# A change to a kernel

A Trainium2 kernel in raw Bass. Each change is traced through the code before it is run; then its result is given, and at the end why.

## The inputs

From the reference program:

~~~python
kernel_name = 'mk_cond_resid_d4_seqx_r2_8cd747'
~~~

The reference program's inputs, by name, type and shape:

~~~text
x: float32 [8, 512, 512]
cond_1024: float32 [8, 512]
mask_Bx1x1xS_ff0: float32 [8, 1, 1, 512]
L0_cond_w_W: float32 [1024, 1024]
L0_cond_w_b: float32 [1024]
L0_cond_wx_W: float32 [512, 512]
L0_cond_wx_b: float32 [512]
L0_cond_wh_W: float32 [512, 512]
L0_cond_wh_b: float32 [512]
L1_cond_Wx: float32 [512, 512]
L1_cond_Wh: float32 [512, 512]
L1_cond_b: float32 [512]
L2_cond_Wx: float32 [512, 512]
L2_cond_Wh: float32 [512, 512]
L2_cond_b: float32 [512]
L3_cond_c_attn_w: float32 [512, 1536]
L3_cond_c_attn_b: float32 [1536]
L3_cond_c_proj_w: float32 [512, 512]
L3_cond_c_proj_b: float32 [512]
L3_cond_uk_w: float32 [512, 512]
L3_cond_uk_b: float32 [512]
L3_cond_uv_w: float32 [512, 512]
L3_cond_uv_b: float32 [512]
~~~

## The kernel

This version passes the check below. Parts that the changes do not touch are left out, as marked.

~~~python
from contextlib import ExitStack
import concourse.bass as bass
from concourse import mybir
F32 = mybir.dt.float32
ALU = mybir.AluOpType
ACT = mybir.ActivationFunctionType
AX = mybir.AxisListType
P = 128
B, T, D = 8, 512, 512
KC = D // P
CH = 16
NCH = T // CH
N = CH * B
ROUNDS = NCH + 4
G0 = 3 * KC
XW = G0 + KC
SLOTS = 2
BIAS_ROWS = [("w_b", 8), ("wh_b", 4), ("wx_b", 4), ("b1", 4), ("b2", 4),
             ("qkv_b", 12), ("proj_b", 4), ("uk_b", 4), ("uv_b", 4)]
BIAS_AT = {}
_at = 0
for _name, _n in BIAS_ROWS:
    BIAS_AT[_name] = _at
    _at += _n
NBIAS = _at
def fills_of(m):
    out = []
    if -1 <= m < NCH - 1:
        out += [(0, g) for g in range(G0)]
    if 0 <= m - 1 < NCH:
        out += [(1, g) for g in range(KC)]
    if 0 <= m - 3 < NCH:
        out += [(2, g) for g in range(KC)]
    return out
def plan(m):
    fills = fills_of(m)
    n = len(fills)
    by_step = [fills[n * s // CH:n * (s + 1) // CH] for s in range(CH)]
    chunk_ops = [[] for _ in range(CH)]
    if m < NCH - 1:
        chunk_ops[0].append(("stage", 0, m + 1))
    at = 1
    for layer, c in ((1, m - 1), (2, m - 3)):
        if 0 <= c < NCH:
            chunk_ops[at].append(("add", layer - 1, c))
            chunk_ops[at + 1].append(("stage", layer, c))
        at += 2
    if 0 <= m - 5 < NCH:
        chunk_ops[at].append(("add", 2, m - 5))
    layers = [l for l, c in ((0, m - 2), (1, m - 4)) if 0 <= c < NCH]
    return {"scan0": 0 <= m < NCH, "scan12": layers, "fills": by_step, "chunk_ops": chunk_ops}
class Mem:
    pass
def clear_signals(nc, mem):
    nc.all_engine_barrier(sems_to_clear=mem.sem_range)
def scan_rounds(nc, mem, sems, first, times):
    plans = [plan(first), plan(first + 1)]
    steps = [(u, t) for u in range(2) for t in range(CH)]
    S = len(steps)
    if times > 1:
        with nc.Fori(0, times) as i:
            scan_block(nc, mem, sems, plans, steps, S, first, i)
            clear_signals(nc, mem)
    else:
        scan_block(nc, mem, sems, plans, steps, S, first, None)
        clear_signals(nc, mem)
def scan_block(nc, mem, sems, plans, steps, S, first, i):
    s = sems
    X, stage, h0, h12, xw0, xw12 = mem.X, mem.stage, mem.h0, mem.h12, mem.xw0, mem.xw12
    def counts(per_step):
        out = [0]
        for u, t in steps:
            out.append(out[-1] + per_step(u, t))
        return out
    n0 = counts(lambda u, t: int(plans[u]["scan0"]))
    n12 = counts(lambda u, t: int(bool(plans[u]["scan12"])))
    nfill = counts(lambda u, t: len(plans[u]["fills"][t]))
    nchunk = counts(lambda u, t: len(plans[u]["chunk_ops"][t]))
    staged = {}
    q = 0
    for u, t in steps:
        for kind, layer, c in plans[u]["chunk_ops"][t]:
            q += 1
            if kind == "stage":
                staged[u, layer] = q
    last_fill = {}
    q = 0
    for u, t in steps:
        for layer, g in plans[u]["fills"][t]:
            q += 1
            last_fill[u, layer] = q
    half = nfill[CH]
    def before(u, t):
        return (u, t - 1) if t else (1 - u, CH - 1)
    with nc.Block(no_gpsimd_drain=True) as block:
        @block.tensor
        def _(pe):
            def main0(n, u, t):
                if n0[n]:
                    pe.wait_ge(s.h0_new, n0[n])
                us, ts = before(u, t)
                for k in range(KC):
                    for j in range(KC):
                        mm = pe.matmul(mem.ps0[32 * j:32 * j + B, 0:G0 // KC * P],
                                       h0[:, us, k, ts, :], mem.wh0[:, k, j, :],
                                       start=(k == 0), stop=(k == KC - 1))
                mm.then_inc(s.main0_done, 1)
            def main12(n, u, t, ks):
                if n12[n] and ks[0] == 0:
                    pe.wait_ge(s.h12_new, n12[n])
                us, ts = before(u, t)
                for k in ks:
                    for l in plans[u]["scan12"]:
                        for j in range(2):
                            at = 32 * (2 * l + j)
                            mm = pe.matmul(mem.ps12[at:at + B, 0:2 * P],
                                           h12[:, us, l, k, ts, :],
                                           mem.wh12[:, l, k, 2 * P * j:2 * P * (j + 1)],
                                           start=(k == 0), stop=(k == KC - 1))
                if ks[-1] == KC - 1:
                    mm.then_inc(s.main12_done, 1)
            fill = 0
            for n, (u, t) in enumerate(steps):
                p = plans[u]
                if p["scan0"]:
                    main0(n, u, t)
                if p["scan12"]:
                    main12(n, u, t, (0, 1))
                if p["scan0"]:
                    pe.wait_ge(s.rows0_copied, n0[n] + 1)
                    for g in range(G0 // KC):
                        mm = pe.transpose(mem.tp0[:, g * P:(g + 1) * P],
                                          mem.rows0[:, g * P:(g + 1) * P], mem.ident[:, :])
                    mm.then_inc(s.turned0, 1)
                if p["scan12"]:
                    main12(n, u, t, (2, 3))
                for layer, g in p["fills"][t]:
                    pe.wait_ge(s.chunk_op, staged[u, layer])
                    if fill >= 2:
                        pe.wait_ge(s.fill_kept, fill - 1)
                    w = mem.wx[layer]
                    for k in range(KC):
                        mm = pe.matmul(mem.fillps[fill % 2][:, 0:N], w[:, k, g * P:(g + 1) * P],
                                       stage[layer][:, k, :], start=(k == 0), stop=(k == KC - 1))
                    mm.then_inc(s.fill_done, 1)
                    fill += 1
                if p["scan12"]:
                    pe.wait_ge(s.rows12_copied, n12[n] + 1)
                    for g in range(2):
                        mm = pe.transpose(mem.tp12[:, g * P:(g + 1) * P],
                                          mem.rows12[:, g * P:(g + 1) * P], mem.ident[:, :])
                    mm.then_inc(s.turned12, 1)
        @block.scalar
        def _(act):
            def tanh12(n, u, t):
                act.wait_ge(s.pre12, n12[n] + 1)
                ls = plans[u]["scan12"]
                l0, l1 = 2 * ls[0], 2 * ls[-1] + 2
                nc.scalar.activation(
                    h12[:, u, :, :, t, :].rearrange("p l (j g) b -> p g (l j) b", g=2)[:, :, l0:l1, :],
                    mem.sum12[:, :, l0:l1, :], ACT.Tanh).then_inc(s.h12_new, 1)
            for n, (u, t) in enumerate(steps):
                p = plans[u]
                if n:
                    v, w = steps[n - 1]
                    if plans[v]["scan12"]:
                        tanh12(n - 1, v, w)
                if n == CH and p["scan12"] and nchunk[CH]:
                    act.wait_ge(s.chunk_op, nchunk[CH])
                if p["scan0"]:
                    act.wait_ge(s.main0_done, n0[n] + 1)
                    nc.scalar.copy(mem.rows0[:, :], mem.ps0[:, 0:G0 // KC * P]).then_inc(s.rows0_copied, 1)
                    act.wait_ge(s.pre0, n0[n] + 1)
                    nc.scalar.activation(mem.gates0[:, :, :], mem.pre0[:, 0:2 * KC, :],
                                         ACT.Sigmoid).then_inc(s.gates0, 1)
                    act.wait_ge(s.memory0, n0[n] + 1)
                    nc.scalar.activation(mem.tanh0[:, :, :], mem.mem0[:, :, :],
                                         ACT.Tanh).then_inc(s.tanh0, 1)
                if p["scan12"]:
                    act.wait_ge(s.main12_done, n12[n] + 1)
                    nc.scalar.copy(mem.rows12[:, :], mem.ps12[:, 0:2 * P]).then_inc(s.rows12_copied, 1)
            u, t = steps[-1]
            if plans[u]["scan12"]:
                tanh12(S - 1, u, t)
        @block.vector
        def _(dve):
            kept = [0]
            def pre12(n, u, t):
                ls = plans[u]["scan12"]
                l0, l1 = 2 * ls[0], 2 * ls[-1] + 2
                dve.wait_ge(s.turned12, n12[n] + 1)
                nc.vector.tensor_tensor(
                    mem.sum12[:, :, l0:l1, :],
                    mem.tp12[:, 0:2 * P].rearrange("p (g j c) -> p g j c", g=2, j=4)[:, :, l0:l1, 0:B],
                    xw12[:, u, :, :, t, :].rearrange("p l (j g) b -> p g (l j) b", g=2)[:, :, l0:l1, :],
                    ALU.add).then_inc(s.pre12, 1)
            def keep_fills(u, t):
                for layer, g in plans[u]["fills"][t]:
                    kept[0] += 1
                    dve.wait_ge(s.fill_done, kept[0])
                    if layer == 0:
                        at = g if g < 2 * KC else g + KC
                        dst = xw0[:, 1 - u, at, :, :]
                        bias = BIAS_AT["w_b"] + g if g < 2 * KC else BIAS_AT["wx_b"] + g - 2 * KC
                    else:
                        dst = xw12[:, 1 - u, layer - 1, g, :, :]
                        bias = BIAS_AT[f"b{layer}"] + g
                    nc.vector.tensor_scalar(
                        dst, mem.fillps[(kept[0] - 1) % 2][:, 0:N].rearrange("p (t b) -> p t b", b=B),
                        mem.biasT[:, bias:bias + 1], None, ALU.add).then_inc(s.fill_kept, 1)
            for n, (u, t) in enumerate(steps):
                p = plans[u]
                if n:
                    v, w = steps[n - 1]
                    if plans[v]["scan12"]:
                        pre12(n - 1, v, w)
                    keep_fills(v, w)
                if n == CH and half:
                    dve.wait_ge(s.fill_kept, half)
                if p["scan0"]:
                    dve.wait_ge(s.turned0, n0[n] + 1)
                    nc.vector.tensor_tensor(
                        mem.pre0[:, :, :],
                        mem.tp0[:, 0:G0 // KC * P].rearrange("p (g c) -> p g c", c=32)[:, :, 0:B],
                        xw0[:, u, 0:G0, t, :], ALU.add).then_inc(s.pre0, 1)
                    dve.wait_ge(s.gates0, n0[n] + 1)
                    nc.vector.tensor_tensor(mem.gated0[:, :, :], mem.gates0[:, 0:KC, :],
                                            mem.pre0[:, 2 * KC:G0, :], ALU.mult).then_inc(s.gated0, 1)
                    dve.wait_ge(s.gated0, n0[n] + 1)
                    nc.vector.tensor_tensor(mem.mem0[:, :, :], mem.gated0[:, :, :],
                                            xw0[:, u, G0:XW, t, :], ALU.add).then_inc(s.memory0, 1)
                    dve.wait_ge(s.tanh0, n0[n] + 1)
                    dve.wait_ge(s.blend0, 2 * n0[n] + 2)
                    nc.vector.tensor_tensor(mem.fresh0[:, :, :], mem.keep0[:, :, :],
                                            mem.tanh0[:, :, :], ALU.mult).then_inc(s.fresh0, 1)
                    dve.wait_ge(s.fresh0, n0[n] + 1)
                    nc.vector.tensor_tensor(h0[:, u, :, t, :], mem.fresh0[:, :, :],
                                            mem.held0[:, :, :], ALU.add).then_inc(s.h0_new, 1)
            u, t = steps[-1]
            if plans[u]["scan12"]:
                pre12(S - 1, u, t)
            keep_fills(u, t)
        @block.gpsimd
        def _(pool):
            def x_chunk(c):
                if i is None:
                    return X[:, :, :, c * CH:(c + 1) * CH]
                return X[:, :, :, bass.ds(i * (2 * CH) + c * CH, CH)]
            done = 0
            for n, (u, t) in enumerate(steps):
                p = plans[u]
                for kind, layer, c in p["chunk_ops"][t]:
                    if kind == "stage":
                        if done:
                            pool.wait_ge(s.chunk_op, done)
                        if u and (0, layer) in last_fill:
                            pool.wait_ge(s.fill_done, last_fill[0, layer])
                        nc.gpsimd.tensor_copy(
                            stage[layer][:, :, :].rearrange("p k (t b) -> p k b t", b=B),
                            x_chunk(c)).then_inc(s.chunk_op, 1)
                    else:
                        if u:
                            if layer == 0:
                                pool.wait_ge(s.h0_new, n0[CH])
                            else:
                                pool.wait_ge(s.h12_new, n12[CH])
                        ring = h0[:, 1 - u, :, :, :] if layer == 0 else h12[:, 1 - u, layer - 1, :, :, :]
                        nc.gpsimd.tensor_tensor(x_chunk(c), x_chunk(c),
                                                ring.rearrange("p k t b -> p k b t"),
                                                ALU.add).then_inc(s.chunk_op, 1)
                    done += 1
                if p["scan0"]:
                    us, ts = before(u, t)
                    if n0[n]:
                        pool.wait_ge(s.h0_new, n0[n])
                    pool.wait_ge(s.gates0, n0[n] + 1)
                    nc.gpsimd.tensor_scalar(mem.keep0[:, :, :], mem.gates0[:, KC:2 * KC, :],
                                            -1.0, 1.0, ALU.mult, ALU.add).then_inc(s.blend0, 1)
                    nc.gpsimd.tensor_tensor(mem.held0[:, :, :], mem.gates0[:, KC:2 * KC, :],
                                            h0[:, us, :, ts, :], ALU.mult).then_inc(s.blend0, 1)
def add_last_chunk(nc, mem):
    with nc.Block(no_gpsimd_drain=True) as block:
        @block.gpsimd
        def _(pool):
            last = mem.X[:, :, :, T - CH:T]
            nc.gpsimd.tensor_tensor(last, last,
                                    mem.h12[:, (NCH - 1) % 2, 1, :, :, :].rearrange("p k t b -> p k b t"), ALU.add)
def setup(nc, mem, sems, a):
    s = sems
    NT = T // P
    tiles = [(b, tc) for b in range(B) for tc in range(NT)]
    loads = []
    for k in range(KC):
        rows = slice(k * P, (k + 1) * P)
        hrows = slice(D + k * P, D + (k + 1) * P)
        for g, src in enumerate((a["w_W"][hrows, 0:D], a["w_W"][hrows, D:2 * D], a["wh_W"][rows, :])):
            loads.append((mem.wh0[:, k, :, g * P:(g + 1) * P], src.rearrange("p (j c) -> p j c", c=P)))
        loads.append((mem.wx[0][:, k, 0:2 * D], a["w_W"][rows, :]))
# ... lines 299 to 304 left out
    XR = 4
    with nc.Block(no_gpsimd_drain=True) as block:
        @block.sync
        def _(sp):
            sp.dma_start(mem.cond_rows[0:B, :], a["cond"]).then_inc(s.small_in, 16)
            for name, n in BIAS_ROWS:
                at = BIAS_AT[name]
                sp.dma_start(mem.bias_rows[at:at + n, :],
                             a[names[name]].rearrange("(r c) -> r c", c=P)).then_inc(s.small_in, 16)
            for q, (b, tc) in enumerate(tiles):
                if q >= XR:
                    sp.wait_ge(s.x_turned, q - XR + 1)
                sp.dma_start(mem.xrows[:, q % XR, :],
                             a["x"][b, tc * P:(tc + 1) * P, :]).then_inc(s.x_in[q % XR], 16)
        @block.scalar
        def _(act):
            for dst, src in loads:
                act.dma_start(dst, src).then_inc(s.weights_in, 16)
            for q, (b, tc) in enumerate(tiles):
                if q % 2:
                    act.wait_ge(s.x_turned, q + 1)
                    nc.scalar.copy(mem.X[:, :, b, tc * P:(tc + 1) * P],
                                   mem.xps[q % 2][:, :].rearrange("p (k t) -> p k t", k=KC)).then_inc(s.x_kept1, 1)
            act.wait_ge(s.weights_in, 16 * len(loads))
        @block.gpsimd
        def _(pool):
            nc.gpsimd.memset(mem.ident[:, :], 0.0).then_inc(s.ident, 1)
            pool.wait_ge(s.ident, 1)
            nc.gpsimd.affine_select(out=mem.ident[:, :], in_=mem.ident[:, :], compare_op=ALU.not_equal,
                                    fill=1.0, base=0, pattern=[[-1, P]],
                                    channel_multiplier=1).then_inc(s.ident, 1)
            nc.gpsimd.memset(mem.xw0[:, :, G0 - KC:G0, :, :], 0.0).then_inc(s.zeroed, 1)
            pool.wait_ge(s.x_kept0, len(tiles) // 2)
            pool.wait_ge(s.x_kept1, len(tiles) // 2)
            nc.gpsimd.tensor_copy(mem.stage[0][:, :, :].rearrange("p k (t b) -> p k b t", b=B),
                                  mem.X[:, :, :, 0:CH]).then_inc(s.chunk_op, 1)
        @block.tensor
        def _(pe):
            pe.wait_ge(s.ident, 2)
            pe.wait_ge(s.small_in, 16 * (1 + len(BIAS_ROWS)))
            for k in range(KC):
                pe.transpose(mem.fillps[0][:, B * k:B * (k + 1)],
                             mem.cond_rows[0:B, k * P:(k + 1) * P], mem.ident[0:B, 0:B])
            pe.transpose(mem.fillps[1][:, 0:NBIAS], mem.bias_rows[0:NBIAS, :],
                         mem.ident[0:NBIAS, 0:NBIAS]).then_inc(s.small_turned, 1)
            for q in range(len(tiles)):
                pe.wait_ge(s.x_in[q % XR], 16 * (q // XR + 1))
                if q >= 2:
                    pe.wait_ge(s.x_kept0 if q % 2 == 0 else s.x_kept1, q // 2)
                for k in range(KC):
                    mm = pe.transpose(mem.xps[q % 2][:, k * P:(k + 1) * P],
                                      mem.xrows[:, q % XR, k * P:(k + 1) * P], mem.ident[:, :])
                mm.then_inc(s.x_turned, 1)
            pe.wait_ge(s.weights_in, 16 * len(loads))
            pe.wait_ge(s.chunk_op, 1)
            pe.wait_ge(s.small_kept, 1)
            for f, (layer, g) in enumerate(fills_of(-1)):
                if f >= 2:
                    pe.wait_ge(s.fill_kept, f - 1)
                for k in range(KC):
                    mm = pe.matmul(mem.fillps[f % 2][:, 0:N], mem.wx[0][:, k, g * P:(g + 1) * P],
                                   mem.stage[0][:, k, :], start=(k == 0), stop=(k == KC - 1))
                mm.then_inc(s.fill_done, 1)
        @block.vector
        def _(dve):
            nc.vector.memset(mem.ps0[:, :], 0.0)
            nc.vector.memset(mem.ps12[:, :], 0.0)
            dve.wait_ge(s.small_turned, 1)
            nc.vector.tensor_copy(mem.biasT[:, :], mem.fillps[1][:, 0:NBIAS]).then_inc(s.bias_kept, 1)
            cond = mem.fillps[0][:, 0:B * KC].rearrange("p (k b) -> p k b", b=B)
            nc.vector.tensor_copy(mem.h0[:, 1, :, CH - 1, :], cond)
            nc.vector.tensor_copy(mem.h12[:, 1, 0, :, CH - 1, :], cond)
            nc.vector.tensor_copy(mem.h12[:, 1, 1, :, CH - 1, :], cond)
            nc.vector.tensor_copy(mem.condT[:, :, :], cond).then_inc(s.small_kept, 1)
            dve.wait_ge(s.bias_kept, 1)
            dve.wait_ge(s.zeroed, 1)
            for slot in range(SLOTS):
                for g in range(KC):
                    at = BIAS_AT["wh_b"] + g
                    addend = mem.xw0[:, slot, G0 - KC + g, :, :]
                    nc.vector.tensor_scalar(addend, addend, mem.biasT[:, at:at + 1], None, ALU.add)
            for q, (b, tc) in enumerate(tiles):
                if q % 2 == 0:
                    dve.wait_ge(s.x_turned, q + 1)
                    nc.vector.tensor_copy(mem.X[:, :, b, tc * P:(tc + 1) * P],
                                          mem.xps[q % 2][:, :].rearrange("p (k t) -> p k t", k=KC)).then_inc(s.x_kept0, 1)
            for f, (layer, g) in enumerate(fills_of(-1)):
                dve.wait_ge(s.fill_done, f + 1)
                at = g if g < 2 * KC else g + KC
                bias = BIAS_AT["w_b"] + g if g < 2 * KC else BIAS_AT["wx_b"] + g - 2 * KC
                nc.vector.tensor_scalar(mem.xw0[:, 0, at, :, :],
                                        mem.fillps[f % 2][:, 0:N].rearrange("p (t b) -> p t b", b=B),
                                        mem.biasT[:, bias:bias + 1], None, ALU.add).then_inc(s.fill_kept, 1)
HG = 4
HPG = 4
HD = P // HPG
QC = T // P
UNITS = HG * QC
RING = 3
LAG = 2
PER_TURN = [4, 2, 1, 1]
TURNS = [HPG // n + 1 for n in PER_TURN]
EXTRAS = 2
FAR = 32
MASK_OUT = -10000.0
FAR_DOWN = -1.0e30
LOWEST = -3.0e38
TRI = [0, P, 3 * P, 6 * P, 10 * P]
def attention_setup(nc, mem, sems, a):
    s = sems
    uk_rows, uv_rows = mem.probsT[:, 0, :, :], mem.probsT[:, 1, :, :]
    ukT, uvT = mem.probsT[:, 2, :, :], mem.probsT[:, 3, :, :]
    turns = [(rows, dst, o, k) for rows, dst in ((uk_rows, ukT), (uv_rows, uvT)) for k in range(KC) for o in range(KC)]
    NTURN = len(turns) // KC
    with nc.Block(no_gpsimd_drain=True) as block:
        @block.sync
        def _(sp):
            sp.dma_start(uk_rows, a["uk_w"].rearrange("(o p) n -> p o n", p=P)).then_inc(s.image_in, 16)
            sp.dma_start(uv_rows, a["uv_w"].rearrange("(o p) n -> p o n", p=P)).then_inc(s.image_in, 16)
            sp.dma_start(mem.row_biases[0:1, 0, :],
                         a["qkv_b"][2 * D:3 * D].rearrange("(o n) -> o n", o=1)).then_inc(s.small_in, 16)
            sp.dma_start(mem.row_biases[0:1, 1, :],
                         a["proj_b"].rearrange("(o n) -> o n", o=1)).then_inc(s.small_in, 16)
            sp.dma_start(mem.w_qkv[:, :, :], a["qkv_w"].rearrange("(k p) n -> p k n", p=P)).then_inc(s.weights_in, 16)
            sp.dma_start(mem.w_proj[:, :, :], a["proj_w"].rearrange("(k p) n -> p k n", p=P)).then_inc(s.weights_in, 16)
            sp.wait_ge(s.weights_in, 32)
        @block.gpsimd
        def _(pool):
            nc.gpsimd.memset(mem.ones[:, :], 1.0).then_inc(s.ident, 1)
            nc.gpsimd.memset(mem.drop_masked[:, :], 0.0).then_inc(s.zeroed, 1)
            nc.gpsimd.memset(mem.drop_kept[:, :], LOWEST).then_inc(s.zeroed, 1)
            pool.wait_ge(s.zeroed, 2)
            nc.gpsimd.affine_select(out=mem.drop_masked[:, :], in_=mem.drop_masked[:, :],
                                    compare_op=ALU.is_ge, fill=FAR_DOWN, base=0,
                                    pattern=[[-1, P]], channel_multiplier=1).then_inc(s.zeroed, 1)
            nc.gpsimd.affine_select(out=mem.drop_kept[:, :], in_=mem.drop_kept[:, :],
                                    compare_op=ALU.is_ge, fill=0.0, base=0,
                                    pattern=[[-1, P]], channel_multiplier=1).then_inc(s.zeroed, 1)
            nc.gpsimd.memset(mem.probs_extra[:, :], 0.0)
            nc.gpsimd.memset(mem.head_wide[:, :], 0.0).then_inc(s.head_wide, 1)
            nc.gpsimd.memset(mem.k_image[:, :, :, :], 0.0).then_inc(s.image_zero, 1)
            nc.gpsimd.memset(mem.v_image[:, :, :, :], 0.0).then_inc(s.image_zero, 1)
        @block.tensor
        def _(pe):
            pe.wait_ge(s.ident, 1)
            pe.wait_ge(s.small_in, 32)
            for q in range(2):
                mm = pe.matmul(mem.banks[q][:, :], mem.ones[0:1, :], mem.row_biases[0:1, q, :],
                               start=True, stop=True)
            mm.then_inc(s.rows_made, 1)
            pe.wait_ge(s.head_wide, 2)
            pe.transpose(mem.banks[6][:, 0:P], mem.head_wide[:, :], mem.ident[:, :]).then_inc(s.head_turned, 1)
            pe.wait_ge(s.image_in, 32)
            for q in range(NTURN):
                if q >= 2:
                    pe.wait_ge(s.turn_kept, q - 1)
                for r in range(KC):
                    rows, dst, o, k = turns[q * KC + r]
                    mm = pe.transpose(mem.banks[2 + q % 2][:, o * P:(o + 1) * P],
                                      rows[:, o, k * P:(k + 1) * P], mem.ident[:, :])
                mm.then_inc(s.turned, 1)
            pe.wait_ge(s.turn_kept, NTURN)
            for q, wT in enumerate((ukT, uvT)):
                for o in range(KC):
                    for k in range(KC):
                        mm = pe.matmul(mem.banks[4 + q][:, B * o:B * (o + 1)],
                                       wT[:, k, o * P:(o + 1) * P], mem.condT[:, k, :],
                                       start=(k == 0), stop=(k == KC - 1))
            mm.then_inc(s.image_made, 1)
        @block.vector
        def _(dve):
            nc.vector.memset(mem.head_rows[:, :], 0.0).then_inc(s.head_zero, 1)
            dve.wait_ge(s.head_zero, 1)
            dve.wait_ge(s.head_wide, 1)
            for g in range(HPG):
                nc.vector.memset(mem.head_rows[HD * g:HD * (g + 1), g:g + 1], 1.0)
                ins = nc.vector.memset(mem.head_wide[HD * g:HD * (g + 1), :].rearrange("p (q c) -> p q c", q=QC)[:, :, EXTRAS * g], 1.0)
            ins.then_inc(s.head_wide, 1)
            nc.vector.memset(mem.tail_sum[:, :], 0.0)
            dve.wait_ge(s.head_turned, 1)
            nc.vector.tensor_copy(mem.head_block[:, :], mem.banks[6][:, 0:P])
            dve.wait_ge(s.rows_made, 1)
            for q in range(2):
                nc.vector.tensor_copy(mem.bias_tiles[:, q, :], mem.banks[q][:, :])
            for q in range(NTURN):
                dve.wait_ge(s.turned, q + 1)
                _, dst, _, k = turns[q * KC]
                nc.vector.tensor_copy(dst[:, k, :], mem.banks[2 + q % 2][:, :]).then_inc(s.turn_kept, 1)
            dve.wait_ge(s.image_made, 1)
            dve.wait_ge(s.image_zero, 2)
            for q, (dst, name) in enumerate(((mem.k_image, "uk_b"), (mem.v_image, "uv_b"))):
                for hg in range(HG):
                    for g in range(HPG):
                        rows = slice(HD * g, HD * (g + 1))
                        col = BIAS_AT[name] + hg
                        nc.vector.tensor_scalar(dst[rows, :, hg, g], mem.banks[4 + q][rows, B * hg:B * (hg + 1)],
                                                mem.biasT[rows, col:col + 1], None, ALU.add)
            at = BIAS_AT["qkv_b"]
            nc.vector.tensor_scalar(mem.q_bias[:, :], mem.biasT[:, at:at + HG], HD ** -0.5, None, ALU.mult)
def attention_pair(nc, mem, sems, a, out, pair):
# ... lines 505 to 520 left out
    PRODUCTS = len(place)
    HEADS = HPG * UNITS
    TURNED = turned_by[-1]
    def batch(u):
        return bass.ds(pair * 2 + u, 1)
    def group_ended(i):
        v = i - LAG
        return units[v][0] if 0 <= v < UNITS and units[v][1] == QC - 1 else None
    with nc.Block(no_gpsimd_drain=True) as block:
        @block.sync
        def _(sp):
            for u in range(2):
                if u:
                    sp.wait_ge(s.rows_made, u)
                sp.dma_start(mem.mask_row[0:1, :], a["mask"][batch(u), :]).then_inc(s.small_in, 16)
            for u in range(2):
                for tc in range(QC):
                    sp.wait_ge(s.out_rows, QC * u + tc + 1)
                    sp.dma_start(out[batch(u), tc * P:(tc + 1) * P, :].rearrange("o t n -> (o t) n"),
                                 mem.out_rows[:, tc % 2, :]).then_inc(s.out_sent[tc % 2], 16)
            sp.wait_ge(s.out_sent[0], 16 * QC)
            sp.wait_ge(s.out_sent[1], 16 * QC)
# ... lines 543 to 575 left out
            def scores(i):
                hg, qc = units[i]
                n = P * (qc + 1)
                pe.wait_ge(s.queries_alone, UNITS * u + i + 1)
                for g in range(HPG):
                    if i:
                        pe.wait_ge(s.scores_read, HEADS * u + HPG * (i - 1) + g + 1)
                    pe.matmul(mem.banks[g][:, 0:n], mem.q_alone[:, i % 2, g, :],
                              mem.kT[:, hg % 2, 0:n], start=True, stop=True).then_inc(s.scores_done, 1)
# ... lines 585 to 673 left out
        @block.scalar
        def _(act):
            def exps(i):
                n = P * (units[i][1] + 1)
                act.wait_ge(s.maxima_ready, UNITS * u + i + 1)
                nc.scalar.activation(mem.probs[:, i % RING, :, 0], mem.neg_max[:, i % RING, :], ACT.Exp,
                                     bias=mem.masked_max[:, 0:1])
                for g in range(HPG):
                    row = mem.probs[:, i % RING, g, 1:EXTRAS + n]
                    nc.scalar.activation(row, row, ACT.Exp, bias=mem.neg_max[:, i % RING, g:g + 1],
                                         accum_out=mem.sums[:, i % RING, g:g + 1]).then_inc(s.exps_done, 1)
            def keep_turn(v):
                hg, qc = units[v]
                if qc == 0 and (u or hg):
                    act.wait_ge(s.weighed, HG * u + hg)
                n, per = qc + 1, PER_TURN[qc]
                for r in range(TURNS[qc]):
                    q = turned_by[v] + r
                    act.wait_ge(s.turned, TURNED * u + q + 1)
                    bank = mem.banks[4 + q % 2]
                    if r < HPG // per:
                        nc.scalar.copy(mem.probsT[:, per * r:per * (r + 1), 0:n, qc * P:(qc + 1) * P],
                                       bank[:, 0:per * n * P].rearrange("p (h k q) -> p h k q", h=per, k=n)).then_inc(s.turn_kept, 1)
                    else:
                        rows = slice(FAR * qc, FAR * qc + EXTRAS * HPG)
                        nc.scalar.copy(mem.probs_extra[rows, qc * P:(qc + 1) * P],
                                       bank[rows, 0:P]).then_inc(s.turn_kept, 1)
            for u in range(2):
                if u:
                    act.wait_ge(s.projecting, 2 * u)
                nc.scalar.copy(mem.xT[:, :, :], mem.X[:, :, batch(u), :].rearrange("p k o t -> p k (o t)")).then_inc(s.x_in_place, 1)
                act.wait_ge(s.masked_ready, u + 1)
                for qc in range(QC - 1):
                    nc.scalar.activation(mem.hidden_rows[:, qc, (qc + 1) * P:T], mem.masked_all[:, (qc + 1) * P:T], ACT.Exp,
                                         bias=mem.neg_masked[:, 0:1], accum_out=mem.tail_sum[:, qc:qc + 1])
                nc.scalar.activation(mem.hidden_col[:, :], mem.masked_col[:, :], ACT.Exp,
                                     bias=mem.neg_masked[:, 0:1]).then_inc(s.hidden_exp, 1)
                for i in range(UNITS + LAG):
                    if 1 <= i <= UNITS:
                        exps(i - 1)
                    if i >= LAG:
                        keep_turn(i - LAG)
        @block.vector
        def _(dve):
# ... lines 718 to 770 left out
            def normalise(i):
# ... lines 772 to 774 left out
                nc.vector.scalar_tensor_tensor(out=mem.sums[:, slot, :], in0=mem.probs[:, slot, :, 0],
                                               scalar=mem.tail_sum[:, qc:qc + 1], in1=mem.sums[:, slot, :],
                                               op0=ALU.mult, op1=ALU.add).then_inc(s.scales, 1)
                dve.wait_ge(s.scales, 2 * UNITS * u + 2 * i + 1)
                nc.vector.reciprocal(mem.scales[:, slot, :], mem.sums[:, slot, :]).then_inc(s.scales, 1)
# ... lines 780 to 789 left out
            for u in range(2):
                dve.wait_ge(s.rows_made, u + 1)
                nc.vector.tensor_scalar(mem.masked_all[:, :], mem.banks[7][:, :], MASK_OUT, None,
                                        ALU.add).then_inc(s.mask_made, 1)
                nc.vector.tensor_copy(mem.mask_all[:, :], mem.banks[7][:, :]).then_inc(s.mask_made, 1)
                nc.vector.tensor_scalar(mem.masked_col[:, :], mem.banks[4][:, 0:QC], MASK_OUT, None, ALU.add)
# ... lines 796 to 800 left out
                for qc in range(QC):
# ... lines 802 to 806 left out
                    ins = nc.vector.tensor_tensor(mem.replacing[:, qc, :], mem.masked_all[:, n:n + P],
                                                  mem.drop_kept[:, :], ALU.add)
                ins.then_inc(s.addends_ready, 1)
                dve.wait_ge(s.addends_ready, u + 1)
# ... lines 811 to 817 left out
                for kc in range(1, QC):
                    dst = mem.hidden_w[:, kc - 1, :].rearrange("p (q g e) -> p q g e", q=QC, e=EXTRAS)[:, 0:kc, 0:HPG, 0]
                    nc.vector.tensor_copy(dst, mem.hidden_col[:, kc:kc + 1].unsqueeze(2).to_broadcast([P, kc, HPG]))
                dve.wait_ge(s.image_kept, u + 1)
                for i in range(UNITS + LAG + 2):
# ... lines 823 to 826 left out
                    if i < UNITS:
                        for job in at_step[i]:
                            keep(u, *job)
                    elif u == 0 and i < UNITS + len(early):
                        keep(1, *early[i - UNITS])
                    hg = group_ended(i - 1) if i else None
                    if hg is not None:
                        dve.wait_ge(s.weighed, HG * u + hg + 1)
                        nc.vector.tensor_copy(mem.attnT[:, hg, :], mem.banks[7][:, :]).then_inc(s.weighed_kept, 1)
                for tc in range(QC):
# ... lines 837 to 839 left out
                    nc.vector.tensor_tensor(mem.out_rows[:, tc % 2, :], mem.banks[tc][:, :],
                                            mem.bias_tiles[:, 1, :], ALU.add).then_inc(s.out_rows, 1)
        @block.gpsimd
        def _(pool):
            def queries_alone(i):
                hg, qc = units[i]
                pool.wait_ge(s.product_kept, PRODUCTS * u + place["q", hg] + 1)
                if i >= 2:
                    pool.wait_ge(s.scores_done, HEADS * u + HPG * (i - 1))
                nc.gpsimd.tensor_tensor(mem.q_alone[:, i % 2, :, :],
                                        mem.qT[:, qc * P:(qc + 1) * P].unsqueeze(1).to_broadcast([P, HPG, P]),
                                        mem.head_rows[:, :].unsqueeze(2).to_broadcast([P, HPG, P]),
                                        ALU.mult).then_inc(s.queries_alone, 1)
            for u in range(2):
                if u:
                    pool.wait_ge(s.product_done, PRODUCTS * u)
                nc.gpsimd.tensor_copy(mem.k_image_b[:, :, :], mem.k_image[:, batch(u), :, :].rearrange("p o h g -> p (o h) g")).then_inc(s.image_b, 1)
                if u:
                    pool.wait_ge(s.projecting, 2 * u)
                nc.gpsimd.memset(mem.widened[:, :, :], 0.0).then_inc(s.wide_zero, 1)
                pool.wait_ge(s.wide_zero, u + 1)
                nc.gpsimd.tensor_copy(
                    mem.v_image_wide[:, :, :].rearrange("p h (q g e) -> p h q g e", q=QC, e=EXTRAS)[:, :, :, 0:HPG, 1],
                    mem.v_image[:, batch(u), :, :].rearrange("p o h g -> p (o h) g").unsqueeze(2).to_broadcast([P, HG, QC, HPG])).then_inc(s.image_b, 1)
                for i in range(UNITS):
                    queries_alone(i)
class Signals:
    def __init__(self, sem):
        self.all = []
        def new(name):
            self.all.append(sem(name))
            return self.all[-1]
        self.small_in = new("small_in")
        self.weights_in = new("weights_in")
# ... lines 874 to 880 left out
        self.x_kept1 = new("x_kept1")
        self.h0_new = new("h0_new")
        self.h12_new = new("h12_new")
        self.main0_done = new("main0_done")
        self.main12_done = new("main12_done")
# ... lines 886 to 888 left out
        self.turned12 = new("turned12")
        self.pre0 = new("pre0")
        self.pre12 = new("pre12")
        self.gates0 = new("gates0")
        self.gated0 = new("gated0")
        self.memory0 = new("memory0")
        self.tanh0 = new("tanh0")
        self.blend0 = new("blend0")
        self.fresh0 = new("fresh0")
        self.fill_done = new("fill_done")
        self.fill_kept = new("fill_kept")
        self.chunk_op = new("chunk_op")
        self.image_in = new("image_in")
        self.rows_made = new("rows_made")
# ... lines 903 to 935 left out
def build(nc, a, out):
    mem = Mem()
    with ExitStack() as ctx:
        def sb(stack, name, shape):
            return stack.enter_context(nc.sbuf_tensor(name, shape, F32))
        def bank(name):
            return ctx.enter_context(nc.psum_tensor(name, [P, 512], F32))
        sems = Signals(lambda name: ctx.enter_context(nc.semaphore(name)))
        nums = [x.num for x in sems.all]
        assert nums == list(range(nums[0], nums[0] + len(nums)))
        mem.sem_range = range(nums[0], nums[-1] + 1)
        banks = [bank(f"bank{q}") for q in range(8)]
        mem.ps0, mem.ps12, mem.tp0, mem.tp12 = banks[0:4]
        mem.fillps = banks[4:6]
        mem.xps = banks[6:8]
        mem.X = sb(ctx, "X", [P, KC, B, T])
        mem.ident = sb(ctx, "ident", [P, P])
        mem.biasT = sb(ctx, "biasT", [P, NBIAS])
        mem.condT = sb(ctx, "condT", [P, KC, B])
        mem.banks = banks
        with ExitStack() as scan:
            mem.h0 = sb(scan, "h0", [P, SLOTS, KC, CH, B])
            mem.h12 = sb(scan, "h12", [P, SLOTS, 2, KC, CH, B])
            mem.wh0 = sb(scan, "wh0", [P, KC, KC, G0 // KC * P])
            mem.wx = [sb(scan, "wx0", [P, KC, 3 * D]), sb(scan, "wx1", [P, KC, D]), sb(scan, "wx2", [P, KC, D])]
            mem.wh12 = sb(scan, "wh12", [P, 2, KC, D])
            mem.xw0 = sb(scan, "xw0", [P, SLOTS, XW, CH, B])
            mem.xw12 = sb(scan, "xw12", [P, SLOTS, 2, KC, CH, B])
            mem.stage = [sb(scan, f"stage{l}", [P, KC, N]) for l in range(3)]
            mem.rows0 = sb(scan, "rows0", [P, G0 // KC * P])
            mem.rows12 = sb(scan, "rows12", [P, 2 * P])
            mem.pre0 = sb(scan, "pre0_sb", [P, G0, B])
            mem.gates0 = sb(scan, "gates0_sb", [P, 2 * KC, B])
            mem.gated0 = sb(scan, "gated0_sb", [P, KC, B])
            mem.mem0 = sb(scan, "mem0", [P, KC, B])
            mem.tanh0 = sb(scan, "tanh0_sb", [P, KC, B])
            mem.keep0 = sb(scan, "keep0", [P, KC, B])
            mem.held0 = sb(scan, "held0", [P, KC, B])
            mem.fresh0 = sb(scan, "fresh0_sb", [P, KC, B])
            mem.sum12 = sb(scan, "sum12", [P, 2, 4, B])
            with ExitStack() as load:
                mem.xrows = sb(load, "xrows", [P, 4, D])
                mem.bias_rows = sb(load, "bias_rows", [P, P])
                mem.cond_rows = sb(load, "cond_rows", [P, D])
                setup(nc, mem, sems, a)
                clear_signals(nc, mem)
            m = 0
            while m < ROUNDS:
                times = (NCH - 2 - m) // 2 if m == 6 else 1
                scan_rounds(nc, mem, sems, m, times)
                m += 2 * times
            add_last_chunk(nc, mem)
            clear_signals(nc, mem)
        mem.w_qkv = sb(ctx, "w_qkv", [P, KC, 3 * D])
        mem.w_proj = sb(ctx, "w_proj", [P, KC, D])
        mem.bias_tiles = sb(ctx, "bias_tiles", [P, 2, D])
        mem.drop_masked = sb(ctx, "drop_masked", [P, P])
        mem.drop_kept = sb(ctx, "drop_kept", [P, P])
        mem.ones = sb(ctx, "ones", [P, P])
        mem.k_image = sb(ctx, "k_image", [P, B, HG, HPG])
        mem.v_image = sb(ctx, "v_image", [P, B, HG, HPG])
        mem.head_rows = sb(ctx, "head_rows", [P, HPG])
        mem.q_bias = sb(ctx, "q_bias", [P, HG])
        mem.probsT = sb(ctx, "probsT", [P, HPG, QC, T])
        mem.xT = sb(ctx, "xT", [P, KC, T])
        mem.row_biases = mem.xT[:, 0:2, :]
        mem.probs_extra = sb(ctx, "probs_extra", [P, T])
        mem.head_block = sb(ctx, "head_block", [P, P])
        mem.tail_sum = sb(ctx, "tail_sum", [P, QC])
        mem.head_wide = mem.xT[:, 2, 0:P]
        mem.q_alone = sb(ctx, "q_alone", [P, 2, HPG, P])
        attention_setup(nc, mem, sems, a)
        clear_signals(nc, mem)
        mem.qT = sb(ctx, "qT", [P, T])
        mem.kT = sb(ctx, "kT", [P, 2, T])
        mem.v = sb(ctx, "v", [P, QC, D])
        mem.attnT = sb(ctx, "attnT", [P, HG, T])
        mem.probs = sb(ctx, "probs", [P, RING, HPG, EXTRAS + T])
        mem.extras = sb(ctx, "extras", [P, RING, HPG * EXTRAS])
        mem.mask_row = sb(ctx, "mask_row", [P, T])
        mem.mask_all = mem.v[:, 0, :]
        mem.widened = mem.attnT[:, 0:2, :]
        mem.v_image_wide = mem.attnT[:, 0, :].rearrange("p (h c) -> p h c", h=HG)
        mem.hidden_w = mem.attnT[:, 1, 0:(QC - 1) * P].rearrange("p (k c) -> p k c", k=QC - 1)
        mem.hidden_rows = mem.probs[:, RING - 1, :, :]
        mem.masked_all = mem.attnT[:, 3, :]
        mem.hidden_v = mem.attnT[:, 3, :]
        mem.masked_col = sb(ctx, "masked_col", [P, QC])
        mem.hidden_col = sb(ctx, "hidden_col", [P, QC])
        mem.neg_masked = sb(ctx, "neg_masked", [P, 1])
        mem.masked_max = sb(ctx, "masked_max", [P, 1])
        mem.addends = sb(ctx, "addends", [P, TRI[-1]])
        mem.replacing = sb(ctx, "replacing", [P, QC, P])
        mem.image_scores = sb(ctx, "image_scores", [P, 2, HPG * QC])
        mem.k_image_b = sb(ctx, "k_image_b", [P, HG, HPG])
        mem.v_extra = sb(ctx, "v_extra", [P, HG, P])
        mem.maxima = sb(ctx, "maxima", [P, RING, HPG])
        mem.top = sb(ctx, "top_sb", [P, HPG])
        mem.neg_max = sb(ctx, "neg_max", [P, RING, HPG])
        mem.sums = sb(ctx, "sums", [P, RING, HPG])
        mem.scales = sb(ctx, "scales_sb", [P, RING, HPG])
        mem.out_rows = mem.probs[:, 0:1, 0:2, 0:T].rearrange("p r g t -> p (r g) t")
# ... lines 1038 to 1040 left out
_INPUTS = {"x": "x", "cond": "cond_1024", "mask": "mask_Bx1x1xS_ff0",
# ... lines 1042 to 1047 left out
def kernel(**inputs):
# ... lines 1049 to 1054 left out
    for short, name in _INPUTS.items():
        v = _np.ascontiguousarray(inputs[name])
        arrays[f"in_{name}_dram"] = v
        args[short] = nc.dram_tensor(f"in_{name}_dram", v.shape, _mybir.dt.from_np(v.dtype), kind="ExternalInput").ap()
    args["mask"] = args["mask"].rearrange("b o1 o2 t -> (b o1 o2) t")
    out = nc.dram_tensor("out_0_dram", (8, 512, 512), _mybir.dt.float32, kind="ExternalOutput").ap()
    build(nc, args, out)
    r = _run(nc, [arrays], core_ids=[0])
    return r.results[0]["out_0_dram"]
~~~

## The check

Each version is built for the chip and then run in the instruction-level simulator with its race detector on. The run must end, and the outputs must be finite and agree with the reference within bounds. A version can fail by a data race, a semaphore race, a deadlock, NaN or inf, wrong values, a read of memory that it has not written, or a refusal by the build. The simulator fills memory that was never written with NaN and refuses most reads of bytes that still belong to an earlier tile.

## Change 1, to the kernel above

~~~diff
--- before.py
+++ after.py
@@ -8,13 +8,15 @@
 P = 128
 B, T, D = 8, 512, 512
 KC = D // P
-CH = 16
+CH = 8
 NCH = T // CH
 N = CH * B
 ROUNDS = NCH + 4
 G0 = 3 * KC
 XW = G0 + KC
 SLOTS = 2
+PER_BLOCK = 4
+RAMP = 8
 BIAS_ROWS = [("w_b", 8), ("wh_b", 4), ("wx_b", 4), ("b1", 4), ("b2", 4),
              ("qkv_b", 12), ("proj_b", 4), ("uk_b", 4), ("uv_b", 4)]
 BIAS_AT = {}
@@ -54,8 +56,8 @@
 def clear_signals(nc, mem):
     nc.all_engine_barrier(sems_to_clear=mem.sem_range)
 def scan_rounds(nc, mem, sems, first, times):
-    plans = [plan(first), plan(first + 1)]
-    steps = [(u, t) for u in range(2) for t in range(CH)]
+    plans = [plan(first + u) for u in range(PER_BLOCK)]
+    steps = [(u, t) for u in range(PER_BLOCK) for t in range(CH)]
     S = len(steps)
     if times > 1:
         with nc.Fori(0, times) as i:
@@ -89,9 +91,8 @@
         for layer, g in plans[u]["fills"][t]:
             q += 1
             last_fill[u, layer] = q
-    half = nfill[CH]
     def before(u, t):
-        return (u, t - 1) if t else (1 - u, CH - 1)
+        return (u % 2, t - 1) if t else (1 - u % 2, CH - 1)
     with nc.Block(no_gpsimd_drain=True) as block:
         @block.tensor
         def _(pe):
@@ -119,7 +120,6 @@
                                            start=(k == 0), stop=(k == KC - 1))
                 if ks[-1] == KC - 1:
                     mm.then_inc(s.main12_done, 1)
-            fill = 0
             for n, (u, t) in enumerate(steps):
                 p = plans[u]
                 if p["scan0"]:
@@ -134,16 +134,15 @@
                     mm.then_inc(s.turned0, 1)
                 if p["scan12"]:
                     main12(n, u, t, (2, 3))
-                for layer, g in p["fills"][t]:
+                if n >= 2 and p["fills"][t] and nfill[n - 1]:
+                    pe.wait_ge(s.fill_kept, nfill[n - 1])
+                for f, (layer, g) in enumerate(p["fills"][t]):
                     pe.wait_ge(s.chunk_op, staged[u, layer])
-                    if fill >= 2:
-                        pe.wait_ge(s.fill_kept, fill - 1)
                     w = mem.wx[layer]
                     for k in range(KC):
-                        mm = pe.matmul(mem.fillps[fill % 2][:, 0:N], w[:, k, g * P:(g + 1) * P],
+                        mm = pe.matmul(mem.fillps[n % 2][:, f * N:(f + 1) * N], w[:, k, g * P:(g + 1) * P],
                                        stage[layer][:, k, :], start=(k == 0), stop=(k == KC - 1))
                     mm.then_inc(s.fill_done, 1)
-                    fill += 1
                 if p["scan12"]:
                     pe.wait_ge(s.rows12_copied, n12[n] + 1)
                     for g in range(2):
@@ -157,7 +156,7 @@
                 ls = plans[u]["scan12"]
                 l0, l1 = 2 * ls[0], 2 * ls[-1] + 2
                 nc.scalar.activation(
-                    h12[:, u, :, :, t, :].rearrange("p l (j g) b -> p g (l j) b", g=2)[:, :, l0:l1, :],
+                    h12[:, u % 2, :, :, t, :].rearrange("p l (j g) b -> p g (l j) b", g=2)[:, :, l0:l1, :],
                     mem.sum12[:, :, l0:l1, :], ACT.Tanh).then_inc(s.h12_new, 1)
             for n, (u, t) in enumerate(steps):
                 p = plans[u]
@@ -165,8 +164,8 @@
                     v, w = steps[n - 1]
                     if plans[v]["scan12"]:
                         tanh12(n - 1, v, w)
-                if n == CH and p["scan12"] and nchunk[CH]:
-                    act.wait_ge(s.chunk_op, nchunk[CH])
+                if n and t == 0 and p["scan12"] and nchunk[n]:
+                    act.wait_ge(s.chunk_op, nchunk[n])
                 if p["scan0"]:
                     act.wait_ge(s.main0_done, n0[n] + 1)
                     nc.scalar.copy(mem.rows0[:, :], mem.ps0[:, 0:G0 // KC * P]).then_inc(s.rows0_copied, 1)
@@ -184,7 +183,6 @@
                 tanh12(S - 1, u, t)
         @block.vector
         def _(dve):
-            kept = [0]
             def pre12(n, u, t):
                 ls = plans[u]["scan12"]
                 l0, l1 = 2 * ls[0], 2 * ls[-1] + 2
@@ -192,21 +190,21 @@
                 nc.vector.tensor_tensor(
                     mem.sum12[:, :, l0:l1, :],
                     mem.tp12[:, 0:2 * P].rearrange("p (g j c) -> p g j c", g=2, j=4)[:, :, l0:l1, 0:B],
-                    xw12[:, u, :, :, t, :].rearrange("p l (j g) b -> p g (l j) b", g=2)[:, :, l0:l1, :],
+                    xw12[:, u % 2, :, :, t, :].rearrange("p l (j g) b -> p g (l j) b", g=2)[:, :, l0:l1, :],
                     ALU.add).then_inc(s.pre12, 1)
-            def keep_fills(u, t):
-                for layer, g in plans[u]["fills"][t]:
-                    kept[0] += 1
-                    dve.wait_ge(s.fill_done, kept[0])
+            def keep_fills(n, u, t):
+                if plans[u]["fills"][t]:
+                    dve.wait_ge(s.fill_done, nfill[n + 1])
+                for f, (layer, g) in enumerate(plans[u]["fills"][t]):
                     if layer == 0:
                         at = g if g < 2 * KC else g + KC
-                        dst = xw0[:, 1 - u, at, :, :]
+                        dst = xw0[:, 1 - u % 2, at, :, :]
                         bias = BIAS_AT["w_b"] + g if g < 2 * KC else BIAS_AT["wx_b"] + g - 2 * KC
                     else:
-                        dst = xw12[:, 1 - u, layer - 1, g, :, :]
+                        dst = xw12[:, 1 - u % 2, layer - 1, g, :, :]
                         bias = BIAS_AT[f"b{layer}"] + g
                     nc.vector.tensor_scalar(
-                        dst, mem.fillps[(kept[0] - 1) % 2][:, 0:N].rearrange("p (t b) -> p t b", b=B),
+                        dst, mem.fillps[n % 2][:, f * N:(f + 1) * N].rearrange("p (t b) -> p t b", b=B),
                         mem.biasT[:, bias:bias + 1], None, ALU.add).then_inc(s.fill_kept, 1)
             for n, (u, t) in enumerate(steps):
                 p = plans[u]
@@ -214,38 +212,38 @@
                     v, w = steps[n - 1]
                     if plans[v]["scan12"]:
                         pre12(n - 1, v, w)
-                    keep_fills(v, w)
-                if n == CH and half:
-                    dve.wait_ge(s.fill_kept, half)
+                    keep_fills(n - 1, v, w)
+                if n and t == 0 and nfill[n]:
+                    dve.wait_ge(s.fill_kept, nfill[n])
                 if p["scan0"]:
                     dve.wait_ge(s.turned0, n0[n] + 1)
                     nc.vector.tensor_tensor(
                         mem.pre0[:, :, :],
                         mem.tp0[:, 0:G0 // KC * P].rearrange("p (g c) -> p g c", c=32)[:, :, 0:B],
-                        xw0[:, u, 0:G0, t, :], ALU.add).then_inc(s.pre0, 1)
+                        xw0[:, u % 2, 0:G0, t, :], ALU.add).then_inc(s.pre0, 1)
                     dve.wait_ge(s.gates0, n0[n] + 1)
                     nc.vector.tensor_tensor(mem.gated0[:, :, :], mem.gates0[:, 0:KC, :],
                                             mem.pre0[:, 2 * KC:G0, :], ALU.mult).then_inc(s.gated0, 1)
                     dve.wait_ge(s.gated0, n0[n] + 1)
                     nc.vector.tensor_tensor(mem.mem0[:, :, :], mem.gated0[:, :, :],
-                                            xw0[:, u, G0:XW, t, :], ALU.add).then_inc(s.memory0, 1)
+                                            xw0[:, u % 2, G0:XW, t, :], ALU.add).then_inc(s.memory0, 1)
                     dve.wait_ge(s.tanh0, n0[n] + 1)
                     dve.wait_ge(s.blend0, 2 * n0[n] + 2)
                     nc.vector.tensor_tensor(mem.fresh0[:, :, :], mem.keep0[:, :, :],
                                             mem.tanh0[:, :, :], ALU.mult).then_inc(s.fresh0, 1)
                     dve.wait_ge(s.fresh0, n0[n] + 1)
-                    nc.vector.tensor_tensor(h0[:, u, :, t, :], mem.fresh0[:, :, :],
+                    nc.vector.tensor_tensor(h0[:, u % 2, :, t, :], mem.fresh0[:, :, :],
                                             mem.held0[:, :, :], ALU.add).then_inc(s.h0_new, 1)
             u, t = steps[-1]
             if plans[u]["scan12"]:
                 pre12(S - 1, u, t)
-            keep_fills(u, t)
+            keep_fills(S - 1, u, t)
         @block.gpsimd
         def _(pool):
             def x_chunk(c):
                 if i is None:
                     return X[:, :, :, c * CH:(c + 1) * CH]
-                return X[:, :, :, bass.ds(i * (2 * CH) + c * CH, CH)]
+                return X[:, :, :, bass.ds(i * (PER_BLOCK * CH) + c * CH, CH)]
             done = 0
             for n, (u, t) in enumerate(steps):
                 p = plans[u]
@@ -253,18 +251,18 @@
                     if kind == "stage":
                         if done:
                             pool.wait_ge(s.chunk_op, done)
-                        if u and (0, layer) in last_fill:
-                            pool.wait_ge(s.fill_done, last_fill[0, layer])
+                        if u and (u - 1, layer) in last_fill:
+                            pool.wait_ge(s.fill_done, last_fill[u - 1, layer])
                         nc.gpsimd.tensor_copy(
                             stage[layer][:, :, :].rearrange("p k (t b) -> p k b t", b=B),
                             x_chunk(c)).then_inc(s.chunk_op, 1)
                     else:
                         if u:
                             if layer == 0:
-                                pool.wait_ge(s.h0_new, n0[CH])
+                                pool.wait_ge(s.h0_new, n0[CH * u])
                             else:
-                                pool.wait_ge(s.h12_new, n12[CH])
-                        ring = h0[:, 1 - u, :, :, :] if layer == 0 else h12[:, 1 - u, layer - 1, :, :, :]
+                                pool.wait_ge(s.h12_new, n12[CH * u])
+                        ring = h0[:, 1 - u % 2, :, :, :] if layer == 0 else h12[:, 1 - u % 2, layer - 1, :, :, :]
                         nc.gpsimd.tensor_tensor(x_chunk(c), x_chunk(c),
                                                 ring.rearrange("p k t b -> p k b t"),
                                                 ALU.add).then_inc(s.chunk_op, 1)
@@ -981,9 +979,9 @@
                 clear_signals(nc, mem)
             m = 0
             while m < ROUNDS:
-                times = (NCH - 2 - m) // 2 if m == 6 else 1
+                times = (NCH - 1 - m) // PER_BLOCK if m == RAMP else 1
                 scan_rounds(nc, mem, sems, m, times)
-                m += 2 * times
+                m += PER_BLOCK * times
             add_last_chunk(nc, mem)
             clear_signals(nc, mem)
         mem.w_qkv = sb(ctx, "w_qkv", [P, KC, 3 * D])
~~~

### Trace

1. The diff, hunk by hunk.
- Constants: `CH` 16→8, so `NCH`=64, `N`=64, `ROUNDS`=68; new `PER_BLOCK`=4, `RAMP`=8.
- `scan_rounds`: four plans per block, 32 steps.
- `half` goes; `before` uses `u % 2`.
- PE: fills of one step share bank `fillps[n % 2]` at columns `f*N`; the wait becomes `fill_kept >= nfill[n - 1]`.
- ACT: slot `u % 2` of `h12`; the `chunk_op` wait comes at every round start but the block's first.
- DVE: slots `u % 2` of `xw0`, `xw12`, `h0`; `keep_fills` waits `fill_done >= nfill[n + 1]`; `fill_kept` wait at every round start but the block's first.
- Pool: `x_chunk` stride 32; `last_fill[u - 1, layer]`; `n0[CH * u]`, `n12[CH * u]`; ring slot `1 - u % 2`.
- `build`: loop trips and the advance of `m`.

2. Block schedule. m=0, 4, then m=8 with times=(64-1-8)//4=13, advancing to 60; then 60 and 64, ending at 68=ROUNDS. The Fori covers rounds 8..59. For all of them m<63 and m-5>=0, so the four plans are the steady plan. The dynamic slice at i=12, c=12 starts at 384+96=480 and ends at 488, inside 512. Round parity equals u%2, since every `first` is even. Chunk 63 of layer 2 is scanned at m=67 in slot 1, matching `(NCH - 1) % 2`=1 in `add_last_chunk`.

3. Do several fills fit one PSUM bank? A steady round has 20 fills over 8 steps, in groups 2,3,2,3,2,3,2,3. Three times 64 fp32 columns is 192, under 512. Each group's `start` at k=0 clears written-bits over the whole bank, as the Trainium skill says of the PSUM zero region. The earlier group in that bank has already finished its four k matmuls, and only bits are cleared, not data. No sum is harmed.

4. Is a fill bank reused too early? Step n writes bank n%2, last used at step n-2. `nfill[n - 1]` counts the fills of steps 0..n-2, so `pe.wait_ge(s.fill_kept, nfill[n - 1])` covers those reads. DVE reads step n-1's group in the other bank meanwhile. DVE's wait on `nfill[n + 1]` covers the whole group before its bank is read, so no PE write meets a DVE read there. Steps 0 and 1 follow the block barrier.

5. Ring slots over four rounds.
- `xw0`/`xw12` are filled in round u for u+1; `if n and t == 0 and nfill[n]` orders the reads, and `pre12(n - 1)` before that wait belongs to the old round.
- `h12`: the pool reads slot 1-u%2 in round u, and ACT rewrites it in round u+1. The first such tanh is issued at iteration n+1, behind `act.wait_ge(s.chunk_op, nchunk[n])`.
- `h0`: the pool add is at t=1; the stage at t=2 waits `chunk_op >= done`, so the add has completed before later `blend0` increments, on which the DVE writes of the next round depend.
- `stage`: rewriting waits for the last fill of round u-1.
These close.

6. Early rounds and initial state. Setup writes `h0[:, 1, :, CH - 1]` and both layers of `h12` at slot 1, step 7. Layer 1 starts at m=2 (u%2=0), reading (1,7); layer 2 starts at m=4, also reading (1,7). At m=2 and m=3 the tanh slice is only l=0, so layer 2's seed survives. Setup fills chunk 0 into `xw0` slot 0, read at m=0.

7. Can a PE fill wait for a stage that the pool cannot reach? The pool does chunk ops before the scan work of each step. Layer 0 is staged at t=0; layer 0 is added at t=1 and layer 1 is staged at t=2; layer 2 is staged at t=4. In a steady round the layer 1 fills are numbers 12..15, beginning at step 5; layer 2's are 16..19, beginning at step 6. Both come after their stages. At m=1 (16 fills) layer 1 begins at step 6. At m=0 only layer 0 is filled, its stage issued at t=0.

8. Round m=63, u=3 of block 60. `if -1 <= m < NCH - 1` is 63<63, false, so there are no layer 0 fills. Layer 1 (c=62) and layer 2 (c=60) give 8 fills over 8 steps, one per step: `by_step[0]` = [(1,0)]. The chunk ops are add(0,62) at t=1, then stage(1,62) at t=2. `scan0` is 0<=63<64, true.
 At n=24 (u=3, t=0) PE runs main0, the `rows0` transposes and main12, then meets `pe.wait_ge(s.chunk_op, staged[u, layer])` for stage(1,62), which the pool issues at n=26.
 Before n=26 the pool must pass n=25, where `pool.wait_ge(s.gates0, n0[n] + 1)` needs gates0>=26. ACT makes that 26th increment after `act.wait_ge(s.main0_done, n0[n] + 1)`, that is main0_done>=26. The 26th main0 is PE's n=25, which stands behind the blocked fill in PE's own queue.

9. Does the passing code have that cycle? There m=31 has 8 fills over 16 steps: 8*0//16=0 and 8*1//16=0, so step 0 has none and step 1 has (1,0). PE has issued step 1's main0 and `rows0` transposes before its fill, so the pool gets gates0 for step 1, enters step 2 and stages first. The margin was exactly one step, and halving `CH` with fixed op positions removes it. The cycle in step 8 is PE→pool→ACT→PE with no other source for the increments: `staged` counts pool operations in order, and only this pool stream raises `chunk_op` in the block.

10. Remaining rounds. m=64 has layer 1 fills at step 0 too, but `scan0` is false there and the pool goes straight to its stage. m=65 and 66 have layer 2 fills from step 1 with the stage at t=4, again without gate waits; their adds wait for h12 counts from rounds PE has already passed. These would not block.

11. Omitted lines in setup concern weights, biases and names, and do not touch this cycle. Buffers shrink or stay, and operand ranks are as before, so no build limit is strained.

12. Weighing. No unordered access turned up in rounds 0..62. The cycle at round 63 is met on every schedule, because it follows from program order on PE and the pool. The forecast is a hang in the block starting at m=60, with PE on `chunk_op`, the pool and ACT waiting behind it.

Verdict before the run: it deadlocks (chance of passing: 3 in 100).

### Result

The version deadlocked.

~~~text
DeadlockException: Deadlock detected!
simulate(): machine quiescent with 59 timeline(s) still parked — deadlock:
  core 0 I-10357: parked on SemWait { wait: SyncWait { sync_type: semaphore, id: 119, ant_name: Some("pre12"), wait_mode: sem_ge_imm, wait_value: Some(25), wait_reg: None }, receive_overhead_ns: 8 }
  core 0 I-10841: parked on SemWait { wait: SyncWait { sync_type: semaphore, id: 117, ant_name: Some("turned12"), wait_mode: sem_ge_imm, wait_value: Some(25), wait_reg: None }, receive_overhead_ns: 7 }
[cut]
~~~

## Trying a fix

Step 8 found the fault. In round 63, `pre12` and `turned12` at 25 are ACT and DVE waiting for step 24's transposes, behind PE's blocked fill; the message is cut thereafter. The repair must put layer 1 and 2 fills after their stages in rounds 63 to 66.

~~~diff
--- before.py
+++ after.py
@@ -36,7 +36,7 @@
     return out
 def plan(m):
-    fills = fills_of(m)
+    fills = ([] if m < NCH - 1 else [None] * G0) + fills_of(m)
     n = len(fills)
-    by_step = [fills[n * s // CH:n * (s + 1) // CH] for s in range(CH)]
+    by_step = [[f for f in fills[n * s // CH:n * (s + 1) // CH] if f] for s in range(CH)]
     chunk_ops = [[] for _ in range(CH)]
     if m < NCH - 1:
~~~

Twelve empty places stand for the missing layer 0 fills. Rounds 63 and 64 then start layer 1 at step 5 and layer 2 at step 6; rounds 65 and 66 start layer 2 at step 6, after its stage at 4. No step exceeds three fills, and `nfill` counts only real ones. Earlier rounds keep their plans. A race hidden behind the hang remains the main risk, though the ring and bank waits hold when recounted. Chance of passing: 88 in 100.

The patched version passed the check.

The patched version passed in the simulator (not run on a chip), and the patch cures the fault while keeping change 1. The cause's "in rounds 63 to 66" asks too much: only round 63's step 0 fill closed the cycle, as step 10 holds for the rest. Moving the fills of rounds 64 to 66 was not needed, and no run tested it alone. Rounds 63 and 64 now have no fills in steps 0 to 4. Issuing stage(1,62) at step 1 in `chunk_ops` is another place for the repair (not run).

## Why change 1 failed

A wait is safe only if the operation that raises its count can be issued without anything that stands behind the wait in the waiting engine's own queue. The rule comes from the code's per-engine program order. In the passing kernel the empty step 0 of m=31 kept it. A chip would hang too (not run), as the Trainium skill lists unsatisfiable semaphore waits among the causes of hangs.

The trace in hindsight. The forecast was right. Step 8 decided it, with step 9 explaining the passing kernel. Step 9's "The cycle in step 8 is PE→pool→ACT→PE" names a true chain of needs, but not the one at which the engines parked. ACT stopped earlier, in `tanh12`, which waits through DVE on PE's transposes, so by the code the parked cycle is PE→pool→ACT→DVE→PE; the printed messages show only the waits on `pre12` and `turned12`. The patched version keeps the plans of the rounds up to 62, so its pass shows that those rounds do not deadlock. That pass settles the closed doubts on banks and ring slots for the simulator only. No deciding step rested on left-out lines.

To carry over. When a chunk length changes while operations keep fixed step positions, recompute in every kind of round, the shortened tail rounds included, the first step of each consumer against its producer's step, allowing for other engines' waits between the two.
